# A change to a kernel

A Trainium2 kernel in raw Bass. Each change is traced through the code before it is run; then its result is given, and at the end why.

## The inputs

The reference program's inputs, by name, type and shape:

~~~text
x: float32 [2, 256, 512]
ctx_1024: float32 [2, 512, 128]
mask_SxS2_ff0: float32 [256, 512]
L0_attn_q_weight: float32 [512, 512]
L0_attn_q_scale: float32 [512]
L0_attn_k_weight: float32 [128, 512]
L0_attn_k_scale: float32 [128]
L0_attn_v_weight: float32 [128, 512]
L0_attn_v_scale: float32 [128]
L0_attn_o_weight: float32 [512, 512]
L0_attn_o_scale: float32 [512]
L0_ffn_qweight: int32 [8, 512, 16]
L0_ffn_lut4: float32 [512, 16]
L0_ffn_lut8: float32 [512, 256]
L0_ffn_bias: float32 [512]
~~~

## The kernel

This version passes the check below. Parts that the changes do not touch are left out, as marked.

~~~python
from contextlib import ExitStack
import concourse.bass as bass
from concourse import mybir
F32 = mybir.dt.float32
BF16 = mybir.dt.bfloat16
I32 = mybir.dt.int32
ALU = mybir.AluOpType
ACT = mybir.ActivationFunctionType
AX = mybir.AxisListType
P = 128
B, S, D = 2, 256, 512
T2 = 512
H, G, HD = 32, 8, 16
R = H // G
N = B * S
NT = N // P
DT = D // P
QT = S // P
KV = G * HD
VW = 32
Q_PART = (0, 0, 1, 1, 0, 2)
K_PART = (0, 1, 0, 1, 2, 0)
SLOTS = len(Q_PART)
KR = SLOTS * HD
EPS = 1e-5
LOWEST = -3.4e38
LUT = 16
PLANES = 4
# ... lines 29 to 38 stand in the diff
    return u // G % B
def group(u):
    return u % G
def key_tiles(u):
    return (T2 if layer(u) else S) // P
def first_chunk(u):
    return sum(key_tiles(v) for v in range(u))
def fills(u):
# ... lines 47 to 84 stand in the diff
        def sem(name):
            return stack.enter_context(nc.semaphore(name))
        ident = sb("ident", [P, P])
        ones = sb("ones", [P, P])
        xT = sb("xT", [P, DT, N])
        wqT = sb("wqT", [P, DT, D])
        wkvT = sb("wkvT", [P, DT, 2 * KV])
        woT = sb("woT", [P, DT, D])
        x = sb("x", [P, NT, D])
        O = sb("O", [P, NT, D])
        QA = sb("QA", [P, H, N], BF16)
        KA1 = sb("KA1", [P, G, N], BF16)
        KA2 = sb("KA2", [P, G, B * T2], BF16)
        V1 = sb("V1", [P, NT, G, VW])
        V2 = sb("V2", [P, B * T2 // P, G, VW])
        SM = sb("SM", [P, SM_RING, R * QT, T2])
        PTs = sb("PTs", [P, PT_RING, R * S])
        maskq = sb("maskq", [P, QT, T2])
        mx = sb("mx", [P, SM_RING, R * QT])
        rsum = sb("rsum", [P, QT, R, 1])
# ... lines 105 to 115 stand in the diff
        parts = sb("parts", [P, 3, DT, P], BF16)
        tmp = sb("tmp", [P, D])
        stats = sb("stats", [P, 6])
# ... lines 119 to 132 stand in the diff
        c_parts = O[:].rearrange("p a d -> p (a d)").bitcast(BF16)[:, 0:3 * B * T2].rearrange("p (s n) -> p s n", s=3)
        bits = QA[:].rearrange("p h n -> p (h n)").bitcast(I32).rearrange(
            "p (o c w b) -> p o c w b", o=DT, c=PLANES, w=WORDS)
        OT = wkvT[:, 0, :]
# ... lines 137 to 148 stand in the diff
        dq2 = nc.dram_tensor("dq2", (NT, 3, D, P), BF16, kind="Internal").ap()
        ld_planes = sem("ld_planes")
# ... lines 151 to 157 stand in the diff
        ld_mask = sem("ld_mask")
        ld_lut = sem("ld_lut")
        const_ready = sem("const_ready")
        pool_own = sem("pool_own")
        dve_own = sem("dve_own")
# ... lines 163 to 172 stand in the diff
        c_split = sem("c_split")
        v2_ready = sem("v2_ready")
        dq_written = sem("dq_written")
        dk_written = sem("dk_written")
        dc_written = sem("dc_written")
        qa_ready = sem("qa_ready")
# ... lines 179 to 182 left out
        sub_done = sem("sub_done")
        t_full = sem("t_full")
        exp_done = sem("exp_done")
        pv_done = sem("pv_done")
# ... lines 187 to 193 stand in the diff
        parts_sent = sem("parts_sent")
        qa2_ready = sem("qa2_ready")
        w_ready = sem("w_ready")
        wT_ready = sem("wT_ready")
        y_ready = sem("y_ready")
        y_sent = sem("y_sent")
        block = stack.enter_context(nc.Block())
        def dma_tile(eng, dst, src, s):
# ... lines 202 to 231 stand in the diff
            sp.wait_ge(dc_written, 48)
            for s in range(SLOTS):
                dma_tile(sp, KA2[s * HD:(s + 1) * HD, :, :], dk2[K_PART[s]].rearrange("(g d) n -> d g n", d=HD), ka2_ready)
            for t in range(NT):
                sp.wait_ge(x1_split, t + 1)
                for s in range(3):
                    dma_tile(sp, dq2[t, s].rearrange("(o p) n -> p o n", p=P), parts[:, s], parts_sent)
                sp.wait_ge(parts_sent, 48 * (t + 1))
                sp.wait_ge(a_full, first_fill(G * (t // QT + 1)))
# ... lines 241 to 243 left out
            for t in range(NT):
                sp.wait_ge(y_ready, t + 1)
                dma_tile(sp, out[t * P:(t + 1) * P, :], O[:, t, :], y_sent)
            sp.wait_ge(y_sent, 16 * NT)
        @block.gpsimd
        def _(pool):
            own = [0]
            def link(ins):
                own[0] += 1
                ins.then_inc(pool_own, 1)
                pool.wait_ge(pool_own, own[0])
            nc.gpsimd.memset(ones[:], 1.0)
            link(nc.gpsimd.memset(ident[:], 0.0))
            nc.gpsimd.affine_select(out=ident[:], in_=ident[:], compare_op=ALU.not_equal, fill=1.0, base=0,
                                    pattern=[[-1, P]], channel_multiplier=1).then_inc(const_ready, 1)
            link(nc.gpsimd.memset(V1[:], 0.0))
            nc.gpsimd.memset(V1[:, :, :, HD:HD + 1], 1.0).then_inc(const_ready, 1)
            pool.wait_ge(ld_ctx, 32)
# ... lines 262 to 264 left out
            nc.gpsimd.tensor_tensor(c_parts[:, 2], cT, c_parts[:, 1], ALU.subtract).then_inc(c_split, 1)
            pool.wait_ge(dk_written, 48)
            link(nc.gpsimd.memset(V2[:], 0.0))
            link(nc.gpsimd.memset(V2[:, :, :, HD:HD + 1], 1.0))
            nc.gpsimd.tensor_copy(V2[:, :, :, 0:HD], cN.rearrange("p (t g d) -> p t g d", g=G, d=HD)).then_inc(v2_ready, 1)
            def shift(u):
                keys = key_tiles(u) * P
                for i in range(R * QT):
                    pool.wait_ge(sm_ready, R * QT * u + i + 1)
                    row = SM[:, u % SM_RING, i, 0:keys]
# ... lines 275 to 280 stand in the diff
            def link(ins):
# ... lines 282 to 344 stand in the diff
            own = [0]
            def link(ins):
                own[0] += 1
                ins.then_inc(dve_own, 1)
                dve.wait_ge(dve_own, own[0])
            vec = nc.vector
            dve.wait_ge(ld_planes, 16)
            for i in range(BITS):
                ins = vec.tensor_scalar(bits[:, :, :, :, i].rearrange("p o c w -> p (o c w)"),
                                        planes[:].rearrange("p o c w -> p (o c w)"), i, 1,
                                        ALU.logical_shift_right, ALU.bitwise_and)
            link(ins)
            plane = [bits[:, :, c].rearrange("p o w b -> p o (w b)") for c in range(PLANES)]
            vec.scalar_tensor_tensor(out=code[:, 0], in0=plane[1], scalar=2.0, in1=plane[0], op0=ALU.mult, op1=ALU.add)
# ... lines 359 to 372 stand in the diff
                link(vec.tensor_copy(dst[1], src))
# ... lines 374 to 404 stand in the diff
                        entry = lut[:, o, j:j + 1]
                        if j == 0:
                            ins = vec.tensor_scalar(w_low[:, o], code[:, 0, o], entry, None, ALU.mult)
                        else:
                            ins = vec.scalar_tensor_tensor(out=w_low[:, o], in0=code[:, j % 2, o], scalar=entry,
                                                           in1=w_low[:, o], op0=ALU.mult, op1=ALU.add)
                        if j == LUT - 1:
                            ins.then_inc(w_ready, 1)
                            yield
                        else:
                            yield link(ins) if o == DT - 1 else ins
            def maxima(u, i):
# ... lines 417 to 423 stand in the diff
                else:
                    for q in range(QT):
# ... lines 426 to 435 stand in the diff
                for q in range(QT):
                    ins = vec.tensor_tensor(
                        O[:, t + q, group(u) * R * HD:(group(u) + 1) * R * HD].rearrange("p (r d) -> p r d", r=R),
# ... lines 439 to 482 stand in the diff
                for i in range(fills(u)):
                    maxima(u, i)
            for u in range(UNITS):
                ahead = fills(u + 2) if u + 2 < UNITS else 0
# ... lines 487 to 528 stand in the diff
                if i == 0:
                    if layer(u):
                        pe.wait_ge(ka2_ready, 16 * SLOTS)
# ... lines 532 to 538 stand in the diff
                    pe.wait_ge(q_out, 1)
                else:
                    pe.wait_ge(v_out, NT)
                if layer(u):
                    h, q = g * R + i // QT, i % QT
                    tok = b * S + q * P
                    last = mm(PA[:, f % 2, :], QA[0:KR, h, tok:tok + P], KA2[0:KR, g, b * T2:(b + 1) * T2], start=True, stop=True)
                else:
                    for q in range(QT):
                        tok = b * S + q * P
                        last = mm(PA[:, f % 2, q * S:(q + 1) * S], QA[0:KR, g * R + i, tok:tok + P],
                                  KA1[0:KR, g, b * S:(b + 1) * S], start=True, stop=True)
                last.then_inc(a_full, 1)
            def scored(f):
                n = first_fill(B * G)
# ... lines 554 to 574 stand in the diff
                if u == B * G and k == 0:
                    pe.wait_ge(v2_ready, 1)
                for r in range(R):
                    last = mm(PO[VW * r:VW * (r + 1), 0:S], V[:, batch(u) * key_tiles(u) + k, group(u), :],
# ... lines 579 to 633 stand in the diff
            for u in range(UNITS):
                ahead = fills(u + 2) if u + 2 < UNITS else 0
                for k in range(key_tiles(u)):
                    turn(u, k)
                    for i in range(k * ahead // key_tiles(u), (k + 1) * ahead // key_tiles(u)):
                        scores(u + 2, i)
                    if k >= 1:
# ... lines 641 to 653 stand in the diff
    import numpy as np
    import concourse.bacc as bacc
    from concourse.bass_utils import run_bass_kernel_spmd
    a = {k: np.asarray(v) for k, v in inputs.items()}
    x = a["x"].reshape(N, D)
    wk, wv = a["L0_attn_k_weight"], a["L0_attn_v_weight"]
# ... lines 660 to 669 stand in the diff
    nc = bacc.Bacc("TRN2", target_bir_lowering=False, num_devices=1)
    arrays, args = {}, []
    for name, v in lay.items():
        v = np.ascontiguousarray(v)
        arrays[f"in_{name}"] = v
        args.append(nc.dram_tensor(f"in_{name}", v.shape, mybir.dt.from_np(v.dtype), kind="ExternalInput").ap())
    out = nc.dram_tensor("out_0", (N, D), F32, kind="ExternalOutput").ap()
    kernel_body(nc, *args, out)
    r = run_bass_kernel_spmd(nc, [arrays], core_ids=[0])
    return r.results[0]["out_0"].reshape(B, S, D)
~~~

## The check

Each version is built for the chip and then run in the instruction-level simulator with its race detector on. The run must end, and the outputs must be finite and agree with the reference within bounds. A version can fail by a data race, a semaphore race, a deadlock, NaN or inf, wrong values, a read of memory that it has not written, or a refusal by the build. The simulator fills memory that was never written with NaN and refuses most reads of bytes that still belong to an earlier tile. The race detector takes semaphore waits and drains, with what follows from them, as order. Queue order serves between TensorE's matmuls and transposes, except in the row-tile case below; on another engine it does not order a compute instruction's write after an earlier compute instruction's read, whatever the distance. It also counts as data races, when nothing orders them, two engines on one PSUM bank and 32-partition quadrant, reads included; two matmuls from different row tiles of one tiling mode into one bank and quadrant; and two Pool instructions in which different Q7 cores both read or both write the same 16 partitions, the cores being counted from each operand's start partition. A wait on an engine's compute instruction covers its earlier compute instructions. Most reads of SBUF or PSUM bytes last written under another tensor's name are refused, padding included.

## Change 1, to the kernel above

~~~diff
--- before.py
+++ after.py
@@ -29,10 +29,13 @@
 BITS = 32
 WORDS = D // BITS
 NORM2 = 64.0 * 64.0
+STEPS = (2, 2)
 LUT_STEPS = (1, 1)
 UNITS = 2 * B * G
 SM_RING = 3
 PT_RING = 3
+T_RING = 3
+Q_SENDS = ((0, 0, 1), (0, 1, 2), (0, 2, 4), (1, 0, 4))
 def layer(u):
     return u // (B * G)
 def batch(u):
@@ -47,38 +50,25 @@
     return R * QT if layer(u) else R
 def first_fill(u):
     return sum(fills(v) for v in range(u))
-def kernel_body(nc, x_tok, x_T, wq_T, wq, wkv_T, wkv, wo_T, wo, scales_in,
+def kernel_body(nc, x_tok, x_T, wq_T, wkv_T, wo_T, scales_in, v_scale, o_scale,
                 ctx, ctx_T, mask, qweight, lut4, lut8, bias, out):
-    SIDE = {(u, k): [] for u in range(UNITS) for k in range(key_tiles(u))}
-    SIDE[(UNITS, 0)] = []
+    SIDE = {c: [] for c in range(first_chunk(UNITS) + 1)}
     for b in range(B):
         for n, t in enumerate(range(b * QT, (b + 1) * QT)):
-            at = G * (b + 1) + 1
-            k = n * key_tiles(at) // QT
-            SIDE[(at, k)].append(("turn_o", t))
-            SIDE[(at + 1, k)].append(("project_o", t))
-            SIDE[(at + 2, k)].append(("turn_x1", t))
-            SIDE[(at + 3, k)].append(("split_x1", t))
-            at = B * G + G * (b + 1) + 1
-            if b < B - 1:
-                SIDE[(at, k)].append(("norm_x2", t))
-                SIDE[(at + 1, 2 * n)].append(("turn_x2", t))
-                SIDE[(at + 2, 2 * n)].append(("ffn", t))
+            at = first_chunk(G * (b + 1) + 1)
+            SIDE[at + 2 * n].append(("turn_o", t))
+            SIDE[at + 2 * n + 1].append(("project_o", t))
+            SIDE[at + 2 * QT + n].append(("turn_x1", t))
+            at = first_chunk(B * G + G * (b + 1) + 1) if b < B - 1 else first_chunk(UNITS)
+            late = b < B - 1
+            SIDE[at].append(("norm_x2", t))
+            SIDE[at + (4 + n) * late].append(("turn_x2", t))
+            SIDE[at + (6 + n) * late].append(("ffn", t))
+    SIDE[first_chunk(UNITS)].sort(key=lambda s: ("norm_x2", "turn_x2", "ffn").index(s[0]))
     for o in range(DT):
-        SIDE[(3 * G + 1, o)].append(("turn_w", o))
-    last = range((B - 1) * QT, B * QT)
-    SIDE[(UNITS, 0)] = [(what, t) for what in ("norm_x2", "turn_x2", "ffn") for t in last]
-    NOT_PM = ("norm_x2", "split_x1")
-    uses = []
-    for u in range(UNITS):
-        for k in range(key_tiles(u)):
-            uses += [s for s in SIDE[(u, k)] if s[0] not in NOT_PM]
-        if u >= 1:
-            uses.append(("turn_unit", u - 1))
-    uses.append(("turn_unit", UNITS - 1))
-    uses += [s for s in SIDE[(UNITS, 0)] if s[0] not in NOT_PM]
-    PM_USE = {k: n for n, k in enumerate(uses)}
-    assert len(PM_USE) == len(uses)
+        SIDE[first_chunk(3 * G + 1) + o].append(("turn_w", o))
+    order = [s for c in sorted(SIDE) for s in SIDE[c] if s[0] != "norm_x2"]
+    PS_USE = {what: n for n, what in enumerate(order)}
     with ExitStack() as stack:
         def sb(name, shape, dt=F32):
             return stack.enter_context(nc.sbuf_tensor(name, shape, dt))
@@ -105,11 +95,10 @@
         idx = sb("idx", [P, DT, D], BF16)
         code = sb("code", [P, 2, DT, D], BF16)
         lut = sb("lut", [P, DT, LUT])
+        vo_scales = maskq[:].rearrange("p q t -> p (q t)")[:, 0:KV + D]
         planes = sb("planes", [P, DT, PLANES, WORDS], I32)
-        scl = sb("scl", [P, 16])
-        mean = sb("mean", [P, 16])
-        sv = sb("sv", [P, KV])
-        so = sb("so", [P, D])
+        scl = sb("scl", [P, DT + 1])
+        wsum = sb("wsum", [P, DT + 1])
         biasb = sb("biasb", [P, D])
         oT = sb("oT", [P, DT, P])
         xq = sb("xq", [P, 2, DT, P])
@@ -119,14 +108,20 @@
         mv = sb("mv", [P, 2])
         var = sb("var", [P, 1])
         root = sb("root", [P, 4])
-        wq_n = SM[:, 0].rearrange("p a t -> p (a t)")[:, 0:DT * D].rearrange("p (o i) -> p o i", o=DT)
-        wkv_n = SM[:, 0].rearrange("p a t -> p (a t)")[:, DT * D:DT * D + 2 * D].rearrange("p (o i) -> p o i", o=2)
-        wo_n = SM[:, 1].rearrange("p a t -> p (a t)")[:, 0:DT * D].rearrange("p (o i) -> p o i", o=DT)
-        cT = SM[:, 1].rearrange("p a t -> p (a t)")[:, DT * D:DT * D + B * T2]
-        cN = SM[:, 1].rearrange("p a t -> p (a t)")[:, DT * D + B * T2:DT * D + 2 * B * T2]
-        qf = SM[:, 2].rearrange("p a t -> p (a t)")[:, 0:DT * N].rearrange("p (o n) -> p o n", o=DT)
-        kf = SM[:, 2].rearrange("p a t -> p (a t)")[:, DT * N:DT * N + N]
-        diag = SM[:, 2].rearrange("p a t -> p (a t)")[:, (DT + 1) * N:(DT + 1) * (N + P)].rearrange("p (o n) -> p o n", o=DT + 1)
+        def free(slot, start, size):
+            return SM[:, slot].rearrange("p a t -> p (a t)")[:, start:start + size]
+        wq_raw = free(0, 0, DT * D).rearrange("p (i o) -> p i o", i=DT)
+        wkv_raw = free(0, DT * D, DT * 2 * KV).rearrange("p (i o) -> p i o", i=DT)
+        abs_q = free(0, DT * (D + 2 * KV), D)
+        abs_kv = free(0, DT * (D + 2 * KV) + D, 2 * KV)
+        wo_raw = free(1, 0, DT * D).rearrange("p (i o) -> p i o", i=DT)
+        cT = free(1, DT * D, B * T2)
+        cN = free(1, DT * D + B * T2, B * T2)
+        qf = free(2, 0, DT * N).rearrange("p (o n) -> p o n", o=DT)
+        kf = free(2, DT * N, N)
+        abs_o = free(2, (DT + 1) * N, D)
+        sv = free(2, (DT + 2) * N, KV)
+        so = tmp[:]
         pt_flat = PTs[:].rearrange("p a t -> p (a t)").bitcast(BF16)
         q_parts = pt_flat[:, 0:3 * DT * N].rearrange("p (s o n) -> p s o n", s=3, o=DT)
         k_parts = V2[:].rearrange("p a g v -> p (a g v)").bitcast(BF16)[:, 0:3 * N].rearrange("p (s n) -> p s n", s=3)
@@ -137,12 +132,14 @@
         x2T = wkvT[:, 1:3, :].rearrange("p a (b n) -> p (a b) n", n=P)
         w_low = xT
         w_lowT = wqT
-        PT = stack.enter_context(nc.psum_tensor("PT", [P, 2, R * S], F32))
+        PT = stack.enter_context(nc.psum_tensor("PT", [P, T_RING, 512], F32))
         PA = stack.enter_context(nc.psum_tensor("PA", [P, 2, 512], F32))
         PO = stack.enter_context(nc.psum_tensor("PO", [P, 512], F32))
         PM = stack.enter_context(nc.psum_tensor("PM", [P, 512], F32))
-        def q_psum(o):
-            return PT[:, o // 2, (o % 2) * N:(o % 2 + 1) * N]
+        PS = stack.enter_context(nc.psum_tensor("PS", [P, 512], F32))
+        def q_psum(b, o):
+            bank = 2 * b + o // 2
+            return (PS[:] if bank == 3 else PT[:, bank, :])[:, (o % 2) * S:(o % 2 + 1) * S]
         dq1 = nc.dram_tensor("dq1", (3, D, N), BF16, kind="Internal").ap()
         dk1 = nc.dram_tensor("dk1", (3, KV, N), BF16, kind="Internal").ap()
         dk2 = nc.dram_tensor("dk2", (3, KV, B * T2), BF16, kind="Internal").ap()
@@ -151,7 +148,7 @@
         ld_x = sem("ld_x")
         ld_wq = sem("ld_wq")
         ld_wkv = sem("ld_wkv")
-        ld_nat = sem("ld_nat")
+        ld_scales = sem("ld_scales")
         ld_wo = sem("ld_wo")
         ld_xn = sem("ld_xn")
         ld_ctx = sem("ld_ctx")
@@ -163,10 +160,11 @@
         act_own = sem("act_own")
         bits_done = sem("bits_done")
         signs = sem("signs")
+        abs_ready = sem("abs_ready")
+        sums_ready = sem("sums_ready")
         scales = sem("scales")
+        wo_scaled = sem("wo_scaled")
         q_ready = sem("q_ready")
-        sv_ready = sem("sv_ready")
-        sv_done = sem("sv_done")
         q_out = sem("q_out")
         v_out = sem("v_out")
         q_split = sem("q_split")
@@ -187,7 +185,8 @@
         po_free = sem("po_free")
         pm_full = sem("pm_full")
         pm_free = sem("pm_free")
-        o_ready = sem("o_ready")
+        ps_full = sem("ps_full")
+        ps_free = sem("ps_free")
         x1_ready = sem("x1_ready")
         x2_ready = sem("x2_ready")
         x1_split = sem("x1_split")
@@ -202,30 +201,33 @@
             eng.dma_start(dst, src).then_inc(s, 16)
         @block.sync
         def _(sp):
-            dma_tile(sp, planes[:], qweight[:, :, 0:PLANES, :], ld_planes)
+            dma_tile(sp, wkv_raw, wkv_T.rearrange("(t p) n -> p t n", p=P), ld_wkv)
             dma_tile(sp, xT[:], x_T.rearrange("(t p) n -> p t n", p=P), ld_x)
-            dma_tile(sp, wqT[:], wq_T.rearrange("(t p) n -> p t n", p=P), ld_wq)
-            dma_tile(sp, wkvT[:], wkv_T.rearrange("(t p) n -> p t n", p=P), ld_wkv)
-            dma_tile(sp, x[:], x_tok.rearrange("(t p) d -> p t d", p=P), ld_xn)
-            dma_tile(sp, woT[:], wo_T.rearrange("(t p) n -> p t n", p=P), ld_wo)
-            dma_tile(sp, maskq[:], mask.rearrange("(t p) k -> p t k", p=P), ld_mask)
+            dma_tile(sp, wq_raw, wq_T.rearrange("(t p) n -> p t n", p=P), ld_wq)
+            dma_tile(sp, cT, ctx_T, ld_ctx)
+            dma_tile(sp, cN.rearrange("p (t d) -> p t d", d=KV), ctx.rearrange("(t p) d -> p t d", p=P), ld_ctx)
+            dma_tile(sp, wo_raw, wo_T.rearrange("(t p) n -> p t n", p=P), ld_wo)
             dma_tile(sp, lut[:], lut4, ld_lut)
+            dma_tile(sp, biasb[:], bias.rearrange("(a o) -> a o", a=1).broadcast_to([P, D]), ld_lut)
             sp.wait_ge(q_split, 1)
             for s in range(3):
                 dma_tile(sp, dk1[s], k_parts[:, s, :], dk_written)
             sp.wait_ge(dk_written, 48)
             for s in range(SLOTS):
                 dma_tile(sp, KA1[s * HD:(s + 1) * HD, :, :], dk1[K_PART[s]].rearrange("(g d) n -> d g n", d=HD), ka1_ready)
-            for b in range(B):
-                tok = slice(b * S, (b + 1) * S)
-                sp.wait_ge(q_split, 2 + b)
+            sp.wait_ge(bits_done, 1)
+            for n, (b, o0, o1) in enumerate(Q_SENDS):
+                tok, rows = slice(b * S, (b + 1) * S), slice(o0 * P, o1 * P)
+                sp.wait_ge(q_split, 2 + n)
                 for s in range(3):
-                    dma_tile(sp, dq1[s, :, tok].rearrange("(o p) n -> p o n", p=P), q_parts[:, s, :, tok], dq_written)
-                sp.wait_ge(dq_written, 48 * (b + 1))
-                if b == 0:
-                    sp.wait_ge(bits_done, 1)
+                    dma_tile(sp, dq1[s, rows, tok].rearrange("(o p) n -> p o n", p=P), q_parts[:, s, o0:o1, tok], dq_written)
+                sp.wait_ge(dq_written, 48 * (n + 1))
                 for s in range(SLOTS):
-                    dma_tile(sp, QA[s * HD:(s + 1) * HD, :, tok], dq1[Q_PART[s], :, tok].rearrange("(h d) n -> d h n", d=HD), qa_ready)
+                    dma_tile(sp, QA[s * HD:(s + 1) * HD, o0 * P // HD:o1 * P // HD, tok],
+                             dq1[Q_PART[s], rows, tok].rearrange("(h d) n -> d h n", d=HD), qa_ready)
+            sp.wait_ge(scales, 4)
+            dma_tile(sp, maskq[:], mask.rearrange("(t p) k -> p t k", p=P), ld_mask)
+            dma_tile(sp, x[:], x_tok.rearrange("(t p) d -> p t d", p=P), ld_xn)
             sp.wait_ge(c_split, 1)
             for s in range(3):
                 dma_tile(sp, dk2[s], c_parts[:, s, :], dc_written)
@@ -275,6 +277,11 @@
                     nc.gpsimd.tensor_scalar(row, row, -1.0, mx[:, u % SM_RING, i:i + 1], ALU.mult, ALU.add).then_inc(sub_done, 1)
             for u in range(UNITS):
                 shift(u)
+                if u == 0:
+                    pool.wait_ge(signs, 3)
+                    pool.wait_ge(scales, 4)
+                    for i in range(DT):
+                        nc.gpsimd.tensor_tensor(woT[:, i, :], woT[:, i, :], so, ALU.mult).then_inc(wo_scaled, 1)
         @block.scalar
         def _(act):
             own = [0]
@@ -282,63 +289,63 @@
                 own[0] += 1
                 ins.then_inc(act_own, 1)
                 act.wait_ge(act_own, own[0])
-            dma_tile(act, wq_n, wq.rearrange("(t p) i -> p t i", p=P), ld_nat)
-            dma_tile(act, wkv_n, wkv.rearrange("(t p) i -> p t i", p=P), ld_nat)
-            dma_tile(act, scl[:, 0:10], scales_in, ld_nat)
-            dma_tile(act, wo_n, wo.rearrange("(t p) i -> p t i", p=P), ld_nat)
-            dma_tile(act, cT, ctx_T, ld_ctx)
-            dma_tile(act, cN.rearrange("p (t d) -> p t d", d=KV), ctx.rearrange("(t p) d -> p t d", p=P), ld_ctx)
-            dma_tile(act, biasb[:], bias.rearrange("(a o) -> a o", a=1).broadcast_to([P, D]), ld_lut)
+            dma_tile(act, planes[:], qweight[:, :, 0:PLANES, :], ld_planes)
+            dma_tile(act, scl[:], scales_in, ld_scales)
+            dma_tile(act, vo_scales[:, 0:KV], v_scale.rearrange("(a o) -> a o", a=1).broadcast_to([P, KV]), ld_scales)
+            dma_tile(act, vo_scales[:, KV:KV + D], o_scale.rearrange("(a o) -> a o", a=1).broadcast_to([P, D]), ld_scales)
+            act.wait_ge(ld_wkv, 16)
+            nc.scalar.activation(wkvT[:], wkv_raw, ACT.Sign).then_inc(signs, 1)
             act.wait_ge(ld_wq, 16)
-            nc.scalar.activation(wqT[:], wqT[:], ACT.Sign).then_inc(signs, 1)
-            act.wait_ge(ld_wkv, 16)
-            nc.scalar.activation(wkvT[:], wkvT[:], ACT.Sign).then_inc(signs, 1)
+            nc.scalar.activation(wqT[:], wq_raw, ACT.Sign).then_inc(signs, 1)
             act.wait_ge(scales, 1)
             act.wait_ge(q_ready, 1)
-            nc.scalar.activation(kf, PA[:, 0, :], ACT.Copy, scale=scl[:, 4:5]).then_inc(q_out, 1)
-            for o in range(DT):
-                act.wait_ge(q_ready, 2 + o)
-                nc.scalar.activation(qf[:, o], q_psum(o), ACT.Copy, scale=scl[:, o:o + 1]).then_inc(q_out, 1)
+            nc.scalar.activation(kf, PA[:, 0, :], ACT.Copy, scale=wsum[:, 4:5]).then_inc(q_out, 1)
+            act.wait_ge(scales, 2)
+            for b in range(B):
+                for o in range(DT):
+                    act.wait_ge(q_ready, 2 + b * DT + (o | 1))
+                    nc.scalar.activation(qf[:, o, b * S:(b + 1) * S], q_psum(b, o), ACT.Copy,
+                                         scale=wsum[:, o:o + 1]).then_inc(q_out, 1)
             act.wait_ge(ld_wo, 16)
-            nc.scalar.activation(woT[:], woT[:], ACT.Sign).then_inc(signs, 1)
+            nc.scalar.activation(woT[:], wo_raw, ACT.Sign).then_inc(signs, 1)
             def exps(u, k):
                 c = first_chunk(u) + k
-                act.wait_ge(t_full, c + 1)
                 if c >= PT_RING:
                     act.wait_ge(pv_done, c - PT_RING + 1)
                 else:
-                    act.wait_ge(dq_written, 48 * B)
-                nc.scalar.activation(PTs[:, c % PT_RING, :], PT[:, c % 2, :], ACT.Exp, scale=-1.0).then_inc(exp_done, 1)
+                    act.wait_ge(dq_written, 48 * len(Q_SENDS))
+                for j in range(2):
+                    act.wait_ge(t_full, 2 * c + j + 1)
+                    nc.scalar.activation(PTs[:, c % PT_RING, j * 512:(j + 1) * 512], PT[:, (2 * c + j) % T_RING, :],
+                                         ACT.Exp, scale=-1.0).then_inc(exp_done, 1)
             def unload(u):
                 act.wait_ge(pv_done, first_chunk(u + 1))
                 if u >= 1:
-                    act.wait_ge(pm_full, PM_USE[("turn_unit", u - 1)] + 1)
+                    act.wait_ge(pm_full, u)
                 nc.scalar.activation(OT, PO[:, 0:S], ACT.Copy).then_inc(po_free, 1)
             def side(what, t):
-                if what == "turn_o":
-                    act.wait_ge(pm_full, PM_USE[(what, t)] + 1)
-                    nc.scalar.activation(oT2[t % 2], PM[:].rearrange("p (o n) -> p o n", o=DT), ACT.Copy).then_inc(pm_free, 1)
+                if what not in ("turn_o", "turn_x1", "turn_x2", "turn_w"):
+                    return
+                act.wait_ge(ps_full, PS_USE[(what, t)] + 1)
+                turned = PS[:].rearrange("p (o n) -> p o n", o=DT)
+                if what in ("turn_o", "turn_x2"):
+                    nc.scalar.activation(oT2[t % 2], turned, ACT.Copy).then_inc(ps_free, 1)
                 if what == "turn_x1":
-                    act.wait_ge(pm_full, PM_USE[(what, t)] + 1)
                     if t >= 2:
                         act.wait_ge(x1_split, t - 1)
-                    nc.scalar.activation(xq[:, t % 2], PM[:].rearrange("p (o n) -> p o n", o=DT), ACT.Copy, scale=0.25).then_inc(pm_free, 1)
-                if what == "turn_x2":
-                    act.wait_ge(pm_full, PM_USE[(what, t)] + 1)
-                    nc.scalar.activation(oT2[t % 2], PM[:].rearrange("p (o n) -> p o n", o=DT), ACT.Copy).then_inc(pm_free, 1)
+                    nc.scalar.activation(xq[:, t % 2], turned, ACT.Copy, scale=HD ** -0.5).then_inc(ps_free, 1)
                 if what == "turn_w":
-                    act.wait_ge(pm_full, PM_USE[(what, t)] + 1)
-                    nc.scalar.activation(w_lowT[:, :, t * P:(t + 1) * P], PM[:].rearrange("p (i n) -> p i n", i=DT), ACT.Copy).then_inc(pm_free, 1)
+                    nc.scalar.activation(w_lowT[:, :, t * P:(t + 1) * P], turned, ACT.Copy).then_inc(ps_free, 1)
             oT2 = (oT[:], x2T)
             for u in range(UNITS):
                 for k in range(key_tiles(u)):
                     exps(u, k)
                     if k == 0 and u >= 1:
                         unload(u - 1)
-                    for what, t in SIDE[(u, k)]:
+                    for what, t in SIDE[first_chunk(u) + k]:
                         side(what, t)
             unload(UNITS - 1)
-            for what, t in SIDE[(UNITS, 0)]:
+            for what, t in SIDE[first_chunk(UNITS)]:
                 side(what, t)
         @block.vector
         def _(dve):
@@ -359,14 +366,18 @@
             link(vec.scalar_tensor_tensor(out=code[:, 1], in0=plane[3], scalar=2.0, in1=plane[2], op0=ALU.mult, op1=ALU.add))
             vec.scalar_tensor_tensor(out=idx[:], in0=code[:, 1], scalar=4.0, in1=code[:, 0], op0=ALU.mult,
                                      op1=ALU.add).then_inc(bits_done, 1)
-            dve.wait_ge(ld_nat, 16 * 4)
-            vec.tensor_reduce(mean[:, 0:4], wq_n, AX.X, ALU.add, apply_absolute_value=True)
-            link(vec.tensor_reduce(mean[:, 4:6], wkv_n, AX.X, ALU.add, apply_absolute_value=True))
-            link(vec.tensor_scalar(mean[:, 0:6], mean[:, 0:6], 1.0 / D, 1e-8, ALU.mult, ALU.max))
-            link(vec.tensor_tensor(scl[:, 0:6], scl[:, 0:6], mean[:, 0:6], ALU.mult))
-            vec.tensor_scalar(scl[:, 0:4], scl[:, 0:4], HD ** -0.5, None, ALU.mult).then_inc(scales, 1)
-            dve.wait_ge(const_ready, 1)
-            vec.tensor_scalar(diag[:, DT, :], ident[:], scl[:, 5:6], None, ALU.mult).then_inc(scales, 1)
+            for n, (raw, total, landed) in enumerate(((wkv_raw, abs_kv, ld_wkv), (wq_raw, abs_q, ld_wq))):
+                dve.wait_ge(landed, 16)
+                vec.tensor_reduce(total, raw.rearrange("p i o -> p o i"), AX.X, ALU.add,
+                                  apply_absolute_value=True).then_inc(abs_ready, 1)
+            def scale(total, given, extra, out_):
+                link(vec.tensor_scalar(out_, total, 1.0 / D, 1e-8, ALU.mult, ALU.max))
+                return vec.scalar_tensor_tensor(out=out_, in0=out_, scalar=extra, in1=given, op0=ALU.mult, op1=ALU.mult)
+            dve.wait_ge(ld_scales, 16 * 3)
+            dve.wait_ge(sums_ready, 1)
+            scale(PM[:, DT:DT + 1], scl[:, 4:5], 1.0, wsum[:, 4:5]).then_inc(scales, 1)
+            dve.wait_ge(sums_ready, 2)
+            scale(PM[:, 0:DT], scl[:, 0:4], HD ** -0.5, wsum[:, 0:4]).then_inc(scales, 1)
             def split(src, dst, done):
                 link(vec.tensor_copy(dst[0], src))
                 link(vec.tensor_tensor(src, src, dst[0], ALU.subtract))
@@ -374,31 +385,27 @@
                 vec.tensor_tensor(dst[2], src, dst[1], ALU.subtract).then_inc(done, 1)
             dve.wait_ge(q_out, 1)
             split(kf, [k_parts[:, s] for s in range(3)], q_split)
-            dve.wait_ge(q_out, 1 + DT)
-            for b in range(B):
+            for b, o0, o1 in Q_SENDS:
+                dve.wait_ge(q_out, 1 + b * DT + o1)
                 tok = slice(b * S, (b + 1) * S)
-                split(qf[:, :, tok], [q_parts[:, s, :, tok] for s in range(3)], q_split)
-            dve.wait_ge(sv_ready, 1)
-            vec.tensor_copy(sv[:], PM[:, 0:KV]).then_inc(sv_done, 1)
-            dve.wait_ge(sv_done, 1)
+                split(qf[:, o0:o1, tok], [q_parts[:, s, o0:o1, tok] for s in range(3)], q_split)
+            link(scale(PM[:, P:P + KV], vo_scales[:, 0:KV], 1.0, sv))
             dve.wait_ge(const_ready, 2)
-            dve.wait_ge(q_ready, 2 + DT)
+            dve.wait_ge(q_ready, 2 + B * DT)
             for t in range(NT):
                 vec.tensor_tensor(V1[:, t, :, 0:HD], PA[:, 1, t * KV:(t + 1) * KV].rearrange("p (g d) -> p g d", g=G),
-                                  sv[:].rearrange("p (g d) -> p g d", g=G), ALU.mult).then_inc(v_out, 1)
-            link(vec.tensor_reduce(mean[:, 6:10], wo_n, AX.X, ALU.add, apply_absolute_value=True))
-            link(vec.tensor_scalar(mean[:, 6:10], mean[:, 6:10], 1.0 / D, 1e-8, ALU.mult, ALU.max))
-            link(vec.tensor_tensor(scl[:, 6:10], scl[:, 6:10], mean[:, 6:10], ALU.mult))
-            for o in range(DT):
-                ins = vec.tensor_scalar(diag[:, o, :], ident[:], scl[:, 6 + o:7 + o], None, ALU.mult)
-            ins.then_inc(scales, 1)
-            dve.wait_ge(sv_ready, 2)
-            vec.tensor_copy(so[:], PO[:]).then_inc(sv_done, 1)
+                                  sv.rearrange("p (g d) -> p g d", g=G), ALU.mult).then_inc(v_out, 1)
+            dve.wait_ge(ld_wo, 16)
+            vec.tensor_reduce(abs_o, wo_raw.rearrange("p i o -> p o i"), AX.X, ALU.add,
+                              apply_absolute_value=True).then_inc(abs_ready, 1)
+            dve.wait_ge(sums_ready, 3)
+            scale(PO[:], vo_scales[:, KV:KV + D], 1.0, so).then_inc(scales, 2)
+            dve.wait_ge(signs, 3)
             dve.wait_ge(c_split, 1)
             dve.wait_ge(v2_ready, 1)
             def weights():
                 dve.wait_ge(ld_lut, 32)
-                dve.wait_ge(q_ready, 2 + DT)
+                dve.wait_ge(q_ready, 2 + B * DT)
                 for j in range(LUT):
                     yield link(vec.tensor_scalar(code[:, j % 2], idx[:], float(j), None, ALU.is_equal))
                     for o in range(DT):
@@ -417,7 +424,7 @@
                 f = first_fill(u) + i
                 dve.wait_ge(a_full, f + 1)
                 if u >= SM_RING:
-                    dve.wait_ge(t_full, first_chunk(u - SM_RING + 1))
+                    dve.wait_ge(t_full, 2 * first_chunk(u - SM_RING + 1))
                 if layer(u):
                     vec.tensor_tensor_reduce(SM[:, u % SM_RING, i, :], PA[:, f % 2, :], maskq[:, i % QT, :], 1.0, LOWEST,
                                              ALU.add, ALU.max, mx[:, u % SM_RING, i:i + 1]).then_inc(sm_ready, 1)
@@ -426,10 +433,9 @@
                         vec.tensor_scalar(SM[:, u % SM_RING, QT * i + q, 0:S], PA[:, f % 2, q * S:(q + 1) * S], 1.0, None,
                                           ALU.mult, ALU.max, accum_out=mx[:, u % SM_RING, QT * i + q:QT * i + q + 1]).then_inc(sm_ready, 1)
             def normalise(u):
-                n = PM_USE[("turn_unit", u)]
                 if u == 0:
                     dve.wait_ge(dc_written, 48)
-                dve.wait_ge(pm_full, n + 1)
+                dve.wait_ge(pm_full, u + 1)
                 pm = PM[:, 0:QT * P].rearrange("p (q r v) -> p q r v", q=QT, r=R)
                 link(vec.reciprocal(rsum[:], pm[:, :, :, HD:HD + 1]))
                 t = batch(u) * QT
@@ -439,44 +445,58 @@
                         pm[:, q, :, 0:HD], rsum[:, q].broadcast_to([P, R, HD]), ALU.mult)
                 ins.then_inc(pm_free, 1)
             def layernorm(src, dst, ready, t):
-                link(vec.bn_stats(stats[:], src))
+                yield link(vec.bn_stats(stats[:], src))
                 link(vec.bn_aggr(mv[:], stats[:]))
                 link(vec.tensor_scalar(var[:], mv[:, 1:2], EPS, None, ALU.add))
                 link(vec.tensor_scalar(root[:, 3:4].bitcast(I32), var[:].bitcast(I32), 1, None, ALU.logical_shift_right))
-                link(vec.tensor_scalar(root[:, 0:1].bitcast(I32), root[:, 3:4].bitcast(I32), -1.0, float(0x5F3759DF),
-                                       ALU.mult, ALU.add))
+                yield link(vec.tensor_scalar(root[:, 0:1].bitcast(I32), root[:, 3:4].bitcast(I32), -1.0, float(0x5F3759DF),
+                                             ALU.mult, ALU.add))
                 for _ in range(3):
                     link(vec.scalar_tensor_tensor(out=root[:, 1:2], in0=root[:, 0:1], scalar=var[:], in1=root[:, 0:1],
                                                   op0=ALU.mult, op1=ALU.mult))
                     link(vec.tensor_scalar(root[:, 2:3], root[:, 1:2], -0.5, 1.5, ALU.mult, ALU.add))
                     link(vec.tensor_tensor(root[:, 0:1], root[:, 0:1], root[:, 2:3], ALU.mult))
+                yield
                 vec.tensor_scalar(dst, src, mv[:, 0:1], root[:, 0:1], ALU.subtract, ALU.mult).then_inc(ready, 1)
                 dve.wait_ge(ready, t + 1)
+                yield
             def side(what, t):
                 if what == "project_o":
-                    dve.wait_ge(pm_full, PM_USE[(what, t)] + 1)
-                    vec.tensor_tensor(tmp[:], PM[:], so[:], ALU.mult).then_inc(pm_free, 1)
-                    dve.wait_ge(pm_free, PM_USE[(what, t)] + 1)
-                    link(vec.tensor_tensor(tmp[:], tmp[:], x[:, t], ALU.add))
-                    layernorm(tmp[:], x[:, t], x1_ready, t)
-                if what == "split_x1":
-                    dve.wait_ge(pm_free, PM_USE[("turn_x1", t)] + 1)
+                    dve.wait_ge(ps_full, PS_USE[(what, t)] + 1)
+                    vec.tensor_tensor(tmp[:], PS[:], x[:, t], ALU.add).then_inc(ps_free, 1)
+                    dve.wait_ge(ps_free, PS_USE[(what, t)] + 1)
+                    yield
+                    yield from layernorm(tmp[:], x[:, t], x1_ready, t)
+                if what == "turn_x1":
+                    dve.wait_ge(ps_free, PS_USE[(what, t)] + 1)
                     if t > 0:
                         dve.wait_ge(parts_sent, 48 * t)
-                    split(xq[:, t % 2], [parts[:, s] for s in range(3)], x1_split)
+                    src = xq[:, t % 2]
+                    link(vec.tensor_copy(parts[:, 0], src))
+                    yield link(vec.tensor_tensor(src, src, parts[:, 0], ALU.subtract))
+                    link(vec.tensor_copy(parts[:, 1], src))
+                    yield vec.tensor_tensor(parts[:, 2], src, parts[:, 1], ALU.subtract).then_inc(x1_split, 1)
                 if what == "norm_x2":
-                    last_unit = B * G + (t // QT + 1) * G - 1
-                    dve.wait_ge(pm_free, PM_USE[("turn_unit", last_unit)] + 1)
-                    link(vec.tensor_tensor(tmp[:], O[:, t], x[:, t], ALU.add))
-                    layernorm(tmp[:], x[:, t], x2_ready, t)
+                    dve.wait_ge(pm_free, B * G + (t // QT + 1) * G)
+                    yield link(vec.tensor_tensor(tmp[:], O[:, t], x[:, t], ALU.add))
+                    yield from layernorm(tmp[:], x[:, t], x2_ready, t)
                 if what == "ffn":
                     dve.wait_ge(x2_ready, t + 1)
-                    link(vec.tensor_tensor(tmp[:], x[:, t], biasb[:], ALU.add))
-                    dve.wait_ge(pm_full, PM_USE[(what, t)] + 1)
-                    vec.tensor_tensor(tmp[:], tmp[:], PM[:], ALU.add).then_inc(pm_free, 1)
-                    dve.wait_ge(pm_free, PM_USE[(what, t)] + 1)
-                    layernorm(tmp[:], O[:, t], y_ready, t)
+                    yield link(vec.tensor_tensor(tmp[:], x[:, t], biasb[:], ALU.add))
+                    dve.wait_ge(ps_full, PS_USE[(what, t)] + 1)
+                    vec.tensor_tensor(tmp[:], tmp[:], PS[:], ALU.add).then_inc(ps_free, 1)
+                    dve.wait_ge(ps_free, PS_USE[(what, t)] + 1)
+                    yield
+                    yield from layernorm(tmp[:], O[:, t], y_ready, t)
+            def between():
+                for c in sorted(SIDE):
+                    for what, t in SIDE[c]:
+                        while now[0] < c:
+                            yield "early"
+                        yield from side(what, t)
             work = weights()
+            now = [-1]
+            rest = between()
             dve.wait_ge(ld_xn, 16)
             dve.wait_ge(ld_mask, 16)
             for u in (0, 1):
@@ -487,42 +507,56 @@
                 for k in range(key_tiles(u)):
                     for i in range(k * ahead // key_tiles(u), (k + 1) * ahead // key_tiles(u)):
                         maxima(u + 2, i)
-                    for _ in range(LUT_STEPS[layer(u)]):
+                    now[0] = first_chunk(u) + k
+                    if u == 3 * G and k == 0:
+                        for _ in work:
+                            pass
+                    steps = STEPS[layer(u)]
+                    while steps and next(rest, "early") != "early":
+                        steps -= 1
+                    for _ in range(min(steps, LUT_STEPS[layer(u)])):
                         next(work, None)
-                    for what, t in SIDE[(u, k)]:
-                        if what == "turn_w" and t == 0:
-                            for _ in work:
-                                pass
-                        side(what, t)
                 if u >= 1:
                     normalise(u - 1)
             normalise(UNITS - 1)
-            for what, t in SIDE[(UNITS, 0)]:
-                side(what, t)
+            now[0] = first_chunk(UNITS)
+            for _ in rest:
+                pass
         @block.tensor
         def _(pe):
             mm = nc.tensor.matmul
+            def sums(cols, total, n, ready):
+                pe.wait_ge(abs_ready, ready)
+                if n == 1:
+                    last = mm(cols, total, ones[:, 0:1], start=True, stop=True)
+                else:
+                    last = mm(cols, ones[:], total, start=True, stop=True)
+                return last
+            pe.wait_ge(const_ready, 1)
+            sums(PM[:, DT:DT + 1], abs_kv[:, 0:KV], 1, 1)
+            sums(PM[:, P:P + KV], abs_kv[:, KV:2 * KV], KV, 1).then_inc(sums_ready, 1)
             pe.wait_ge(ld_x, 16)
-            pe.wait_ge(signs, 2)
+            pe.wait_ge(signs, 1)
             for i in range(DT):
                 last = mm(PA[:, 0, :], wkvT[:, i, 0:KV], xT[:, i, :], start=(i == 0), stop=(i == DT - 1))
             last.then_inc(q_ready, 1)
+            pe.wait_ge(scales, 1)
             for o in range(DT):
-                for i in range(DT):
-                    last = mm(q_psum(o), wqT[:, i, o * P:(o + 1) * P], xT[:, i, :], start=(i == 0), stop=(i == DT - 1))
-                last.then_inc(q_ready, 1)
+                last = sums(PM[:, o:o + 1], abs_q[:, o * P:(o + 1) * P], 1, 2)
+            last.then_inc(sums_ready, 1)
+            pe.wait_ge(signs, 2)
+            for b in range(B):
+                for o in range(DT):
+                    for i in range(DT):
+                        last = mm(q_psum(b, o), wqT[:, i, o * P:(o + 1) * P], xT[:, i, b * S:(b + 1) * S],
+                                  start=(i == 0), stop=(i == DT - 1))
+                    last.then_inc(q_ready, 1)
             for t in range(NT):
                 for i in range(DT):
                     last = mm(PA[:, 1, t * KV:(t + 1) * KV], xT[:, i, t * P:(t + 1) * P], wkvT[:, i, KV:2 * KV],
                               start=(i == 0), stop=(i == DT - 1))
             last.then_inc(q_ready, 1)
-            pe.wait_ge(scales, 2)
-            pe.wait_ge(const_ready, 1)
-            mm(PM[:, 0:KV], ones[:], diag[:, DT, :], start=True, stop=True).then_inc(sv_ready, 1)
-            pe.wait_ge(scales, 3)
-            for o in range(DT):
-                last = mm(PO[:, o * P:(o + 1) * P], ones[:], diag[:, o, :], start=True, stop=True)
-            last.then_inc(sv_ready, 1)
+            sums(PO[:], abs_o, D, 3).then_inc(sums_ready, 1)
             def scores(u, i):
                 f = first_fill(u) + i
                 b, g = batch(u), group(u)
@@ -532,7 +566,8 @@
                         pe.wait_ge(qa2_ready, 16 * SLOTS * QT * (b + 1))
                     else:
                         pe.wait_ge(ka1_ready, 16 * SLOTS)
-                        pe.wait_ge(qa_ready, 16 * SLOTS * (b + 1))
+                        sends = [n for n, (sb_, o0, o1) in enumerate(Q_SENDS) if sb_ == b and o0 <= g * R * HD // P < o1]
+                        pe.wait_ge(qa_ready, 16 * SLOTS * (sends[0] + 1))
                 if f >= 2:
                     pe.wait_ge(sm_ready, scored(f - 2))
                 elif f == 0:
@@ -554,21 +589,23 @@
                 return QT * (f + 1) if f < n else QT * n + f + 1 - n
             def turn(u, k):
                 c = first_chunk(u) + k
-                if c < 2:
-                    pe.wait_ge(q_out, 1 + DT)
-                else:
-                    pe.wait_ge(exp_done, c - 1)
-                for i in range(R * QT):
-                    if k == 0:
-                        pe.wait_ge(sub_done, R * QT * u + i + 1)
-                    last = nc.tensor.transpose(PT[:, c % 2, i * P:(i + 1) * P],
-                                               SM[:, u % SM_RING, i, k * P:(k + 1) * P], ident[:])
-                last.then_inc(t_full, 1)
+                for j in range(2):
+                    n = 2 * c + j
+                    if n < T_RING:
+                        pe.wait_ge(q_out, 1 + B * DT)
+                    else:
+                        pe.wait_ge(exp_done, n - T_RING + 1)
+                    for i in range(4 * j, 4 * j + 4):
+                        if k == 0:
+                            pe.wait_ge(sub_done, R * QT * u + i + 1)
+                        last = nc.tensor.transpose(PT[:, n % T_RING, (i % 4) * P:(i % 4 + 1) * P],
+                                                   SM[:, u % SM_RING, i, k * P:(k + 1) * P], ident[:])
+                    last.then_inc(t_full, 1)
             def product(u, k):
                 c = first_chunk(u) + k
-                pe.wait_ge(exp_done, c + 1)
+                pe.wait_ge(exp_done, 2 * c + 2)
                 if k == 0 and u == 0:
-                    pe.wait_ge(sv_done, 2)
+                    pe.wait_ge(scales, 4)
                 if k == 0 and u >= 1:
                     pe.wait_ge(po_free, u)
                 V = V2 if layer(u) else V1
@@ -579,55 +616,48 @@
                               PTs[:, c % PT_RING, r * S:(r + 1) * S], start=(k == 0), stop=(k == key_tiles(u) - 1),
                               tile_position=(0, VW * r))
                 last.then_inc(pv_done, 1)
-            def pm_claim(n):
+            def ps_claim(n):
                 if n == 0:
-                    pe.wait_ge(sv_done, 1)
+                    pe.wait_ge(q_out, 1 + B * DT)
                 else:
-                    pe.wait_ge(pm_free, n)
+                    pe.wait_ge(ps_free, n)
             def turn_unit(u):
                 pe.wait_ge(po_free, u + 1)
-                pm_claim(PM_USE[("turn_unit", u)])
+                if u == 0:
+                    pe.wait_ge(scales, 4)
+                else:
+                    pe.wait_ge(pm_free, u)
                 for q in range(QT):
                     last = nc.tensor.transpose(PM[:, q * P:(q + 1) * P], OT[:, q * P:(q + 1) * P], ident[:])
                 last.then_inc(pm_full, 1)
             def side(what, t):
-                if what in NOT_PM:
+                if what == "norm_x2":
                     return
-                n = PM_USE[(what, t)]
+                n = PS_USE[(what, t)]
                 tile = oT if t % 2 == 0 else x2T
                 if what == "turn_o":
-                    u = (t // QT + 1) * G - 1
-                    pe.wait_ge(pm_free, PM_USE[("turn_unit", u)] + 1)
-                    pm_claim(n)
-                    for i in range(DT):
-                        last = nc.tensor.transpose(PM[:, i * P:(i + 1) * P], O[:, t, i * P:(i + 1) * P], ident[:])
-                if what == "project_o":
-                    pe.wait_ge(signs, 3)
-                    pe.wait_ge(pm_free, PM_USE[("turn_o", t)] + 1)
-                    pm_claim(n)
-                    for i in range(DT):
-                        last = mm(PM[:], tile[:, i, :], woT[:, i, :], start=(i == 0), stop=(i == DT - 1))
+                    pe.wait_ge(pm_free, (t // QT + 1) * G)
                 if what == "turn_x1":
                     pe.wait_ge(x1_ready, t + 1)
-                    pm_claim(n)
-                    for i in range(DT):
-                        last = nc.tensor.transpose(PM[:, i * P:(i + 1) * P], x[:, t, i * P:(i + 1) * P], ident[:])
                 if what == "turn_x2":
                     pe.wait_ge(x2_ready, t + 1)
-                    pm_claim(n)
-                    for i in range(DT):
-                        last = nc.tensor.transpose(PM[:, i * P:(i + 1) * P], x[:, t, i * P:(i + 1) * P], ident[:])
                 if what == "turn_w":
                     pe.wait_ge(w_ready, t + 1)
-                    pm_claim(n)
+                ps_claim(n)
+                if what == "project_o":
+                    pe.wait_ge(wo_scaled, DT)
+                    pe.wait_ge(ps_free, PS_USE[("turn_o", t)] + 1)
                     for i in range(DT):
-                        last = nc.tensor.transpose(PM[:, i * P:(i + 1) * P], w_low[:, t, i * P:(i + 1) * P], ident[:])
-                if what == "ffn":
-                    pe.wait_ge(pm_free, max(PM_USE[("turn_x2", t)], PM_USE[("turn_w", DT - 1)]) + 1)
-                    pm_claim(n)
+                        last = mm(PS[:], tile[:, i, :], woT[:, i, :], start=(i == 0), stop=(i == DT - 1))
+                elif what == "ffn":
+                    pe.wait_ge(ps_free, max(PS_USE[("turn_x2", t)], PS_USE[("turn_w", DT - 1)]) + 1)
                     for i in range(DT):
-                        last = mm(PM[:], tile[:, i, :], w_lowT[:, i, :], start=(i == 0), stop=(i == DT - 1))
-                last.then_inc(pm_full, 1)
+                        last = mm(PS[:], tile[:, i, :], w_lowT[:, i, :], start=(i == 0), stop=(i == DT - 1))
+                else:
+                    src = {"turn_o": O, "turn_x1": x, "turn_x2": x, "turn_w": w_low}[what]
+                    for i in range(DT):
+                        last = nc.tensor.transpose(PS[:, i * P:(i + 1) * P], src[:, t, i * P:(i + 1) * P], ident[:])
+                last.then_inc(ps_full, 1)
             for u in (0, 1):
                 for i in range(fills(u)):
                     scores(u, i)
@@ -641,13 +671,13 @@
                         product(u, k - 1)
                     elif u >= 1:
                         product(u - 1, key_tiles(u - 1) - 1)
-                    for what, t in SIDE[(u, k)]:
+                    for what, t in SIDE[first_chunk(u) + k]:
                         side(what, t)
                 if u >= 1:
                     turn_unit(u - 1)
             product(UNITS - 1, key_tiles(UNITS - 1) - 1)
             turn_unit(UNITS - 1)
-            for what, t in SIDE[(UNITS, 0)]:
+            for what, t in SIDE[first_chunk(UNITS)]:
                 side(what, t)
 _OUT = ((B, S, D), "float32")
 def kernel(**inputs):
@@ -660,10 +690,10 @@
     wkv = np.concatenate([wk, wv], axis=0)
     ctx = a["ctx_1024"].reshape(B * T2, KV)
     lay = {
-        "x_tok": x, "x_T": x.T, "wq_T": a["L0_attn_q_weight"].T, "wq": a["L0_attn_q_weight"],
-        "wkv_T": wkv.T, "wkv": wkv, "wo_T": a["L0_attn_o_weight"].T, "wo": a["L0_attn_o_weight"],
-        "scales": np.concatenate([a[f"L0_attn_{n}_scale"].reshape(-1, P).T for n in "qkvo"], axis=1),
-        "ctx": ctx, "ctx_T": ctx.T, "mask": a["mask_SxS2_ff0"],
+        "x_tok": x, "x_T": x.T, "wq_T": a["L0_attn_q_weight"].T, "wkv_T": wkv.T, "wo_T": a["L0_attn_o_weight"].T,
+        "scales": np.concatenate([a[f"L0_attn_{n}_scale"].reshape(-1, P).T for n in "qk"], axis=1),
+        "v_scale": a["L0_attn_v_scale"], "o_scale": a["L0_attn_o_scale"],
+                "ctx": ctx, "ctx_T": ctx.T, "mask": a["mask_SxS2_ff0"],
         "qweight": a["L0_ffn_qweight"].reshape(8, DT, P, WORDS).transpose(2, 1, 0, 3),
         "lut4": a["L0_ffn_lut4"].reshape(DT, P, LUT).transpose(1, 0, 2), "lut8": a["L0_ffn_lut8"], "bias": a["L0_ffn_bias"],
     }
~~~

### Trace

1. The diff by hunk.
- Constants: `STEPS`, `T_RING = 3`, `Q_SENDS`.
- `SIDE` keyed by chunk; `PM_USE` gives way to `PS_USE`.
- SBUF: `vo_scales` over `maskq`, `wsum`; `sv`, `so`, `mean`, `diag` dropped; new views in `SM`, `so = tmp`.
- PSUM: `PT` three banks, new `PS`, `q_psum(b, o)`.
- Semaphores: `ld_scales`, `abs_ready`, `sums_ready`, `wo_scaled`, `ps_full`, `ps_free`.
- SP: new load order, four q sends, mask and x later. Pool: scales `woT`. ACT: signs from raw weights, exps in halves. DVE: sums, `scale`, generator `between`. PE: `sums`, half-chunk turns, PM and PS separated. Host inputs follow.

2. Space. PSUM banks are PT 3 + PA 2 + PO 1 + PM 1 + PS 1 = 8, exactly all. An SM slot holds 8·512 = 4096 floats. Slot 0: raw q to 2048, kv to 3072, abs_q to 3584, abs_kv to 3840. Slot 1: 2048 + 1024 + 1024 = 4096. Slot 2: qf to 2048, kf to 2560, abs_o to 3072, sv to 3200. All disjoint. SBUF shrinks.

3. Are the sums correct? `mm(cols, total, ones[:, 0:1])` gives, on partition m, the sum of total[p, m]. The wide form gives column sums on every partition. `total` already sums |w| over i, so 1/D completes the mean. In PM, a later `start=True` clears bits for columns P:P+KV but not data, as the Trainium skill's PSUM page states, and nothing accumulates afterwards. `pe.wait_ge(const_ready, 1)` covers `ones`, since its memset precedes a linked one.

4. PM bank conflicts. DVE reads PM after `sums_ready` 1. PE's next PM write waits `scales` 1, attached after that linked read. DVE reads columns 0:4 after `sums_ready` 2 and P:P+KV later; PE next touches PM in `turn_unit(0)`, after `scales` 4. Counts are 1, 2, then +2 = 4. PO is read before the same increment, and product(0,0) waits for 4. The increment of 2 is on a compute instruction: the Trainium skill's overview says compute semaphores go by 1, contrasting with DMA's 16. Whether 2 is refused cannot be read from the code; an addition of 2 has the intended count. This remains a small build risk.

5. q projection. q_ready is 1 after k, 2+4b+o after each group, 10 after V. ACT waits `2 + b * DT + (o | 1)`: for b=1,o=2 that is 9, when both groups in PS have ended. So no PE write meets an ACT read in one bank. PE's T tiles and `ps_claim(0)` wait `q_out` 9 = 1 + B·DT. Closed.

6. Reuse of SM. Can maxima(0) overwrite wq_raw or wkv_raw too early? DVE waits `signs` 3, and its own reductions precede linked instructions. PE's reads of abs_kv, abs_q and abs_o are covered by sums_ready 1, 2, 3. Slot 1's context is covered by `c_split` and `v2_ready`; slot 2's qf and sv reads precede DVE links. Closed.

7. `vo_scales` is in maskq. Three `ld_scales` DMAs make 48, waited for. SP writes the mask only after `scales` 4, which covers both scale reads. `so` is tmp: Pool reads it before `wo_scaled`; the first later tmp write waits for project_o's ps_full, and PE issued that after `wo_scaled` 4. Pool writes woT after ACT's `signs` 3. Closed.

8. Q sends. q_split reaches 5; sends wait 2,3,4,5. dq_written ends at 192, and ACT's first PTs writes wait `48 * len(Q_SENDS)` = 192. Groups 0-1 pick send 0, 2-3 send 1, 4-7 send 2; all b=1 groups pick send 3. Head ranges 0:8, 8:16, 16:32 fit. `bits_done` precedes QA writes. Can qa_ready 96 be met by another send's increments? Each send's DMAs go out without a qa_ready wait for the previous six. The DMA page does not promise completion order per queue. The old form waited 96(b+1) with exactly this structure and passed, so this detector has tolerated that pattern, although hardware order is not shown; that precedent is evidence, not a safety proof.

9. T ring. Tile n=2c+j uses bank n%3 after `exp_done` n−2: n=3 needs count 1, the first half freeing bank 0. For the last chunk 95, n=191 needs 189, meaning tiles 0 to 188. Product waits 2c+2; SM reuse waits `2 * first_chunk(u-2)` t_full, covering all halves of u−3. Turn(c) needs only the first half-exp of c−1, whose pv wait is c−3, already issued. No cycle.

10. Does lazy DVE work deadlock PE? PE's side at c must need only DVE steps up to c. Chunk 18: turn_o 0; 19: project_o 0; 20: turn_o 1; 21: project_o 1; 22, 23: turn_x1.
- DVE at 19: PS read, bn_stats; 20: seed, Newton; 21: final write (x1_ready 1), next PS read; 22: stats, seed; 23: Newton, final write (x1_ready 2).
- PE at 22 needs x1_ready 1 and ps_free 4: done in 21. PE at 23 needs x1_ready 2: produced in 23, after maxima whose scores PE already issued.
- Splits follow at 24 and 25; scores(16) comes at chunk 28. The b=1 pass at 36 to 41 has the same spacing; ACT's x1_split waits 1 and 2 were met earlier.

11. Late work. norm_x2 begins at 68 with pm_free 24, met by normalise(23) after 67. x2_ready 1 is reached at 70, 2 at 72; turn_x2 runs at 72 and 73. turn_w at 68..71 finds weights drained at u=24, chunk 64. At 74 DVE does the bias add then PS read; PE at 75 gets that free. At 96 the sorted list puts norms, turns, then ffns, with the rest drained. No cycle.

12. Are ps_free increments from ACT and DVE ambiguous? Every PE use n waits ps_free n before issuing, so only one is outstanding. PM is serial too: from u = 1 on `turn_unit(u)` waits pm_free u before writing PM, and `unload(u)` waits pm_full u before replacing OT. Interleaved generator work shares no temporary with weights, maxima or normalise: none of these uses tmp, stats, mv or root.

13. Host and operands. Argument order matches `kernel_body`. scl is [P, 5]. `v_scale.rearrange("(a o) -> a o", a=1)` needs one-dimensional scales, as the input list gives them; earlier they were reshaped. Pool operands are all SBUF; each DVE op has at most one PSUM input. woT's free axis is the output channel, so scaling by `so` equals the old multiply.

14. Weighing: the riskiest accesses are `so` living in tmp, closed by `pe.wait_ge(wo_scaled, DT)`, and the x1_ready wait at chunk 23, closed by the step count in step 10. What remains is the increment of 2 and the qa_ready tolerance. The forecast is a pass.

Verdict before the run: it passes the check (chance of passing: 85 in 100).

### Result

The version passed the check.

## Why change 1 passed

A near version failed with a data race:

~~~text
PsumBankConflict: PSUM bank conflict (core 0): Activation READ(PT) and the earlier PE WRITE(PT) both use PSUM bank 0, partitions 0-31, and nothing orders them: the earlier instruction is PE instruction #18 and engine Activation is only synchronized with PE instructions through #14.
Prior Instruction I-2859 :  PE Matmult out=[dt.float32@PT_set+256:[[1536, 128], [1, 256]]] in=[dt.float32@xT_set+1536:[[2048, 128], [1, 256]], dt.float32@wqT_set+1664:[[2048, 128], [1, 128]]] start_tensor_calc=False stop_tensor_calc=True tile_size=(128, 128) tile_position=(0, 0)  update:S[q_ready]++1
[cut]
~~~

From that version to this one:

~~~diff
--- before.py
+++ after.py
@@ -122,5 +122,5 @@
         abs_o = free(2, (DT + 1) * N, D)
         sv = free(2, (DT + 2) * N, KV)
-        so = free(2, (DT + 3) * N, D)
+        so = tmp[:]
         pt_flat = PTs[:].rearrange("p a t -> p (a t)").bitcast(BF16)
         q_parts = pt_flat[:, 0:3 * DT * N].rearrange("p (s o n) -> p s o n", s=3, o=DT)
@@ -304,5 +304,5 @@
             for b in range(B):
                 for o in range(DT):
-                    act.wait_ge(q_ready, 2 + b * DT + o)
+                    act.wait_ge(q_ready, 2 + b * DT + (o | 1))
                     nc.scalar.activation(qf[:, o, b * S:(b + 1) * S], q_psum(b, o), ACT.Copy,
                                          scale=wsum[:, o:o + 1]).then_inc(q_out, 1)
@@ -401,4 +401,5 @@
             dve.wait_ge(sums_ready, 3)
             scale(PO[:], vo_scales[:, KV:KV + D], 1.0, so).then_inc(scales, 2)
+            dve.wait_ge(signs, 3)
             dve.wait_ge(c_split, 1)
             dve.wait_ge(v2_ready, 1)
~~~

The easiest break is the evacuation of the q projection. `q_psum(b, o)` puts two groups in one bank: `bank = 2 * b + o // 2`. PE increments `q_ready` after each group, so a wait for group o alone lets ACT read a bank while PE writes the other half.

The near version did this with `act.wait_ge(q_ready, 2 + b * DT + o)`. Counting PE matmuls gives 2 sums, 4 for k, 4 sums and 4 per q group. Group b=0, o=0 therefore ends at #14, and o=1 ends at #18. The message names exactly these: Activation synchronized through #14, and PE #18 writing `PT_set+256` from `wqT_set+1664`, which is i=3, o=1.

With `(o | 1)`, both reads of a pair wait for the odd group. For b=0 the values are 3, 3, 5, 5, and for b=1 they are 7, 7, 9, 9. All writes to a bank then end before its first read. Later writers wait `q_out` 9.

The deciding rule, in the message and in the Trainium skill's PSUM page, is that two engines on one bank and quadrant need an order even at disjoint columns. That page reports a hardware error and wrong data for an actual overlap. Neither version is shown run on a chip (not run).

The trace in hindsight. Step 5 decided it: its value 9 for b=1, o=2 and its bank argument are right, although step 14 ranked other accesses as riskier.

Step 3 holds: the later `start=True` sums into columns 0:DT clear the bits of the whole 2 KiB bank in the written quadrants, columns P:P+KV included. The data there stays and nothing accumulates onto it.

Step 12 is false in "Every PE use n waits ps_free n": use 0 waits `q_out` 9, and only uses from 1 on wait `ps_free`.

The pass settles the build doubt about the increment of 2. It shows that the detector accepts the `qa_ready` counts. Whether several DMAs in flight on one semaphore are safe there on the chip stays open (not run); step 8 leaned on precedent.

To carry over. When a change packs several matmul groups into one PSUM bank and quadrant and another engine drains them one by one, check that each drain waits for the last group written there, not just its own columns, or that the groups it does not wait for wait for the drain.
